# A change to a kernel

A Trainium2 kernel in Tile. Each change is traced through the code before it is run; then its result is given, and at the end why.

## The inputs

The reference program's inputs, by name, type and shape:

~~~text
x: float32 [64, 128, 256]
ctx_1024: float32 [64, 128, 256]
mask_BxSxS2_ik1: int32 [64, 128, 128]
L0_attn_W_attn: float32 [256, 768]
L0_attn_b_attn: float32 [768]
L0_attn_W_proj: float32 [256, 256]
L0_attn_b_proj: float32 [256]
L0_attn_bias_table: float32 [32, 16]
L0_xattn_Wq: float32 [256, 256]
L0_xattn_Wk: float32 [256, 256]
L0_xattn_Wv: float32 [256, 256]
L0_xattn_Wo: float32 [256, 256]
L0_ffn_w_gate: float32 [704, 256]
L0_ffn_w_up: float32 [704, 256]
L0_ffn_w_down: float32 [256, 704]
~~~

## The kernel

This version passes the check below. Lines that stand in the diff are not repeated here, as marked.

~~~python
import math
from contextlib import ExitStack
import concourse.bass as bass
import concourse.tile as tile
from concourse import mybir
# ... lines 6 to 12 stand in the diff
AX = mybir.AxisListType
# ... lines 14 to 160 stand in the diff
        for b in range(GB):
# ... lines 162 to 358 stand in the diff
                    kn = min(P, FF - kt * P)
# ... lines 360 to 409 stand in the diff
    hot = np.zeros((NBUCKET + 1, 255), np.float32)
    for j in range(255):
        d = j - 127
        if d < 0:
            hot[NBUCKET, j] = 1.0
            continue
        b = d
        if d >= max_exact:
            b = max_exact + int(math.log(d / max_exact) / math.log(128 / max_exact) * (NBUCKET - max_exact))
        hot[min(b, NBUCKET - 1), j] = 1.0
    both = np.zeros((NBUCKET + 1, 2, 256), np.float32)
# ... lines 421 to 462 stand in the diff
        "w_up": i["L0_ffn_w_up"],
        "w_down": i["L0_ffn_w_down"],
    }
def kernel(**inputs):
    import numpy as _np
    import concourse.bacc as _bacc
    from concourse.bass_utils import run_bass_kernel_spmd as _run
    nc = _bacc.Bacc("TRN2", target_bir_lowering=False, num_devices=1)
    arrays, args = {}, []
    for name, a in _layout({k: _np.asarray(v) for k, v in inputs.items()}).items():
        a = _np.ascontiguousarray(a)
        arrays[f"in_{name}_dram"] = a
        args.append(nc.dram_tensor(f"in_{name}_dram", a.shape, mybir.dt.from_np(a.dtype), kind="ExternalInput").ap())
    args.append(nc.dram_tensor("out_0_dram", (NB, T, C), F32, kind="ExternalOutput").ap())
    with tile.TileContext(nc) as tc:
        kernel_body(tc, *args)
    r = _run(nc, [arrays], core_ids=[0])
    return r.results[0]["out_0_dram"]
~~~

## The check

Each version is built for the chip and then run in the instruction-level simulator with its race detector on. The run must end, and the outputs must be finite and agree with the reference within bounds. A version can fail by a data race, a semaphore race, a deadlock, NaN or inf, wrong values, a read of memory that it has not written, or a refusal by the build. The simulator fills memory that was never written with NaN and refuses most reads of bytes that still belong to an earlier tile. Tile gives a tile its slot at its first write; tiles of one tag take their slots in the order in which the code first writes them, while other ready work may be reordered; a deadlock over slots is found when the kernel is built.

## Change 1, to the kernel above

~~~diff
--- before.py
+++ after.py
@@ -6,7 +6,9 @@
 from concourse.masks import make_identity
 from concourse._compat import with_exitstack
 F32 = mybir.dt.float32
+F32R = mybir.dt.float32r
 BF16 = mybir.dt.bfloat16
+F16 = mybir.dt.float16
 I32 = mybir.dt.int32
 AF = mybir.ActivationFunctionType
 ALU = mybir.AluOpType
@@ -14,147 +16,109 @@
 P = 128
 NB, T, C = 64, 128, 256
 H, DK = 16, 16
-NHG, NHR = 4, 4
 NBUCKET = 32
 FF = 704
 QB = 16
 GB = 2
 GT = GB * T
+NG = NB // GB
+HB = 4
 NEG = -(2.0**100)
 EPS = 1e-5
 BELOW_ONE = 1.0 - 2.0**-24
 ROUND_C = 1.5 * 2.0**22
 EXP_BITS = 0x7F800000
+LIFT = 12.0 * math.log(2.0)
 WB = 88
 NKD = 6
+NROW = 6 * DK
+NST = 4
 @with_exitstack
 def kernel_body(
     ctx: ExitStack,
     tc: tile.TileContext,
     x, cx, mask, wq1, wk1, wv1, bq1, bk1, bv1, wp1, bp1, table, onehot, flip,
-    wq2, wk2, kone, wv2, wo2, w_gate, w_up, w_down, out,
+    wq2, wk2, wv2, wo2, w_gate, w_up, w_down, out,
 ):
     nc = tc.nc
     PSUM = bass.MemoryType.PSUM
+    DRAM = bass.MemoryType.DRAM
     const = ctx.enter_context(tc.tile_pool(name="const", bufs=1))
-    ps_mm = ctx.enter_context(tc.tile_pool(name="ps_mm", bufs=4, space=PSUM))
+    ps_mm = ctx.enter_context(tc.tile_pool(name="ps_mm", bufs=3, space=PSUM))
     ps_sc = ctx.enter_context(tc.tile_pool(name="ps_sc", bufs=4, space=PSUM))
+    ps_y = ctx.enter_context(tc.tile_pool(name="ps_y", bufs=1, space=PSUM))
+    io = ctx.enter_context(tc.tile_pool(name="io", bufs=2))
+    act = ctx.enter_context(tc.tile_pool(name="act", bufs=2))
+    att = ctx.enter_context(tc.tile_pool(name="att", bufs=2))
+    ff = ctx.enter_context(tc.tile_pool(name="ff", bufs=1))
+    small = ctx.enter_context(tc.tile_pool(name="small", bufs=4))
+    dram = ctx.enter_context(tc.tile_pool(name="dram", bufs=4, space=DRAM))
     def mm_tile(name):
         return ps_mm.tile([P, 512], F32, tag="mm", name=name)
     ident = const.tile([P, P], F32, name="ident")
     make_identity(nc, ident)
     ident_b = const.tile([P, P], BF16, name="ident_b")
     nc.vector.tensor_copy(ident_b, ident)
-    eps_t = const.tile([P, 1], F32, name="eps_t")
-    nc.vector.memset(eps_t, EPS)
-    def load_w(src, name):
-        t = const.tile([P, src.shape[0] // P, src.shape[1]], F32, name=name)
-        nc.sync.dma_start(t, src.rearrange("(c p) n -> p c n", p=P))
-        return t
-    def load_rows(src, name):
-        t = const.tile([P, src.shape[1]], F32, name=name)
+    ident_r = const.tile([P, P], F32R, name="ident_r")
+    nc.vector.tensor_copy(ident_r, ident)
+    mhalf = const.tile([P, GB], F32, name="mhalf")
+    nc.vector.memset(mhalf, -0.5)
+    def split(dst_h, dst_l, src):
+        nc.scalar.copy(dst_h, src)
+        nc.vector.tensor_tensor(dst_l, src, dst_h.bitcast(F32), ALU.subtract)
+    def load_w(src, name, scale=None):
+        st = ff.tile([P, 2, C], F32, tag="hf", bufs=2, name=f"{name}_st")
+        nc.sync.dma_start(st, src.rearrange("(c p) n -> p c n", p=P))
+        if scale is not None:
+            nc.vector.tensor_scalar(st, st, scale, None, ALU.mult)
+        w = const.tile([P, 2, 2, C], F32R, name=name)
+        split(w[:, 0], w[:, 1], st)
+        return w
+    def load_rows(pool, src, name, **kw):
+        t = pool.tile([P, src.shape[1]], F32, name=name, **kw)
         nc.sync.dma_start(t, src.to_broadcast([P, src.shape[1]]))
         return t
     def load_flat(src, name):
         t = const.tile(list(src.shape), F32, name=name)
         nc.sync.dma_start(t, src)
         return t
-    wk2_sb, wv2_sb = load_w(wk2, "wk2_sb"), load_w(wv2, "wv2_sb")
-    wq1_sb, wk1_sb, wv1_sb = load_w(wq1, "wq1_sb"), load_w(wk1, "wk1_sb"), load_w(wv1, "wv1_sb")
-    wp1_sb = load_w(wp1, "wp1_sb")
-    wq2_sb, wo2_sb = load_w(wq2, "wq2_sb"), load_w(wo2, "wo2_sb")
-    bq1_sb, bk1_sb, kone_sb = load_flat(bq1, "bq1_sb"), load_flat(bk1, "bk1_sb"), load_flat(kone, "kone_sb")
-    bv1_sb, bp1_sb = load_rows(bv1, "bv1_sb"), load_rows(bp1, "bp1_sb")
-    NPAD = 3
-    pads = []
-    for i in range(NPAD):
-        t = const.tile([P, NHG, P], F32, name=f"pad{i}")
-        nc.gpsimd.memset(t, 0.0)
-        pads.append(t)
-    def fp4(pool, dst, src, rows, n, tag, nm):
+    bq1_sb, bk1_sb = load_flat(bq1, "bq1_sb"), load_flat(bk1, "bk1_sb")
+    nc.vector.tensor_scalar(bq1_sb, bq1_sb, 1.0 / math.sqrt(DK), None, ALU.mult)
+    bias_q = const.tile([P, H, T], BF16, name="bias_q")
+    bias_k = const.tile([P, 2, H, T], F32R, name="bias_k")
+    wgu = const.tile([P, 2, 2, 2, FF], F32R, name="wgu")
+    wd = const.tile([P, 2, NKD, C], F32R, name="wd")
+    bvp = const.tile([P, C], F32, name="bvp")
+    qst, kst = [], []
+    for i in range(NST):
+        qst.append(const.tile([P, H, T], BF16, name=f"qst{i}"))
+        kst.append(const.tile([P, H, T], BF16, name=f"kst{i}"))
+        nc.gpsimd.memset(kst[i][NROW : NROW + 2], 1.0)
+    def fp4(dst, src, rows, n, nm, half=False, exact=False):
         nb = n // QB
-        amax = pool.tile([P, nb], F32, tag=f"{tag}_amax", name=f"amax_{nm}")[:rows]
-        rec = pool.tile([P, nb], F32, tag=f"{tag}_rec", name=f"rec_{nm}")[:rows]
-        xn = pool.tile([P, n], F32, tag=f"{tag}_xn", name=f"xn_{nm}")[:rows]
-        st = pool.tile([P, n], F32, tag=f"{tag}_st", name=f"st_{nm}")[:rows]
+        amax = small.tile([P, FF // QB], F32, tag="amax", bufs=2, name=f"amax_{nm}")[:rows, :nb]
+        rec = small.tile([P, FF // QB], F32, tag="rec", bufs=2, name=f"rec_{nm}")[:rows, :nb]
+        xn = ff.tile([P, FF], F32, tag="xn", name=f"xn_{nm}")[:rows, :n]
+        st = ff.tile([P, FF], F32, tag="st", name=f"st_{nm}")[:rows, :n]
+        f = 0.5 if half else 1.0
         def blk(ap):
             return ap.rearrange("p (b k) -> p b k", k=QB)
         def bcast(ap):
             return ap.unsqueeze(2).to_broadcast([rows, nb, QB])
         nc.vector.tensor_reduce(amax, blk(src), AX.X, ALU.max, apply_absolute_value=True)
-        nc.vector.tensor_scalar(amax, amax, 1.0 / 6.0, 1e-12, ALU.mult, ALU.max)
+        nc.vector.tensor_scalar(amax, amax, f / 6.0, 1e-12, ALU.mult, ALU.max)
         nc.vector.reciprocal(rec, amax)
-        nc.vector.tensor_tensor(blk(xn), blk(src), bcast(rec), ALU.mult)
-        nc.vector.tensor_scalar(xn, xn, BELOW_ONE, None, ALU.mult)
-        nc.vector.tensor_scalar(xn.bitcast(I32), xn.bitcast(I32), 1, None, ALU.bitwise_or)
+        if exact:
+            nc.vector.tensor_tensor(blk(xn), blk(src), bcast(rec), ALU.mult)
+            nc.vector.tensor_scalar(xn, xn, BELOW_ONE, None, ALU.mult)
+            nc.vector.tensor_scalar(xn.bitcast(I32), xn.bitcast(I32), 1, None, ALU.bitwise_or)
+        else:
+            nc.vector.scalar_tensor_tensor(blk(xn), blk(src), f * BELOW_ONE, bcast(rec), ALU.mult, ALU.mult)
         nc.vector.tensor_scalar(st.bitcast(I32), xn.bitcast(I32), EXP_BITS, None, ALU.bitwise_and)
         nc.vector.tensor_scalar(st, st, 1.0, ROUND_C, ALU.max, ALU.mult)
         nc.vector.tensor_tensor(xn, xn, st, ALU.add)
         nc.gpsimd.tensor_tensor(xn, xn, st, ALU.subtract)
         nc.gpsimd.tensor_tensor(blk(dst), blk(xn), bcast(amax), ALU.mult)
-    wgu = const.tile([P, 2, 2, FF], F32, name="wgu")
-    wd = const.tile([P, NKD, C], F32, name="wd")
-    bias_q = const.tile([P, NHR, NHG, T], F32, name="bias_q")
-    bias_k = const.tile([P, NHR, NHG, T], F32, name="bias_k")
-    with tc.tile_pool(name="bprep", bufs=1) as bp, tc.tile_pool(
-        name="bdram", bufs=1, space=bass.MemoryType.DRAM
-    ) as bd:
-        tab_sb = bp.tile([NBUCKET + 1, H], F32, name="tab_sb")
-        nc.scalar.dma_start(tab_sb, table)
-        oh_sb = bp.tile([NBUCKET + 1, 2, 256], F32, name="oh_sb")
-        nc.scalar.dma_start(oh_sb, onehot)
-        flip_sb = bp.tile([P, P], F32, name="flip_sb")
-        nc.scalar.dma_start(flip_sb, flip)
-        line = mm_tile("line")
-        nc.tensor.matmul(line[:H, :], tab_sb, oh_sb.rearrange("b o j -> b (o j)"), start=True, stop=True)
-        line_sb = bp.tile([H, 2, 256], F32, name="line_sb")
-        nc.vector.tensor_copy(line_sb.rearrange("h o j -> h (o j)"), line[:H, :])
-        line_d = bd.tile([H, 2, 256], F32, name="line_d")
-        nc.sync.dma_start(line_d, line_sb)
-        for o, dst in ((0, bias_q), (1, bias_k)):
-            rev = bp.tile([P, NHR, NHG, T], F32, name=f"rev{o}")
-            for r in range(NHR):
-                src = bass.AP(
-                    tensor=line_d.tensor,
-                    offset=line_d.offset + r * 512 + o * 256,
-                    ap=[[1, P], [NHR * 512, NHG], [1, T]],
-                )
-                nc.sync.dma_start(rev[:, r], src)
-            for r in range(NHR):
-                fp = mm_tile(f"fl{o}{r}")
-                nc.tensor.matmul(fp, flip_sb, rev[:, r].rearrange("p g t -> p (g t)"), start=True, stop=True)
-                nc.scalar.copy(dst[:, r].rearrange("p g t -> p (g t)"), fp)
-    with tc.tile_pool(name="wprep", bufs=1) as wpool:
-        for m, src in ((0, w_gate), (1, w_up)):
-            wn = wpool.tile([P, 8, C], F32, tag="wn", name=f"wn{m}")
-            wf = wn.rearrange("p a k -> p (a k)")
-            nc.scalar.dma_start(wn[:WB], src.rearrange("(a p) k -> p a k", p=WB))
-            fp4(wpool, wf[:WB], wf[:WB], WB, 8 * C, "w", f"w{m}")
-            for a in range(8):
-                tp = mm_tile(f"wt{m}{a}")
-                for k in range(2):
-                    nc.tensor.transpose(tp[:, k * P : k * P + WB], wn[:WB, a, k * P : (k + 1) * P], ident[:WB, :WB])
-                nc.scalar.copy(
-                    wgu[:, :, m, a * WB : (a + 1) * WB],
-                    tp[:, : 2 * P].rearrange("p (k n) -> p k n", k=2)[:, :, :WB],
-                )
-        wn = wpool.tile([P, 2, FF], F32, tag="wn", name="wnd")
-        wf = wn.rearrange("p a k -> p (a k)")
-        nc.scalar.dma_start(wn, w_down.rearrange("(a p) k -> p a k", p=P))
-        fp4(wpool, wf, wf, P, 2 * FF, "w", "wd")
-        for kt in range(NKD):
-            kn = min(P, FF - kt * P)
-            tp = mm_tile(f"wdt{kt}")
-            for a in range(2):
-                nc.tensor.transpose(tp[:kn, a * P : (a + 1) * P], wn[:, a, kt * P : kt * P + kn], ident)
-            nc.scalar.copy(wd[:kn, kt, :], tp[:kn, :C])
-    io = ctx.enter_context(tc.tile_pool(name="io", bufs=2))
-    act = ctx.enter_context(tc.tile_pool(name="act", bufs=2))
-    qk = ctx.enter_context(tc.tile_pool(name="qk", bufs=3))
-    att = ctx.enter_context(tc.tile_pool(name="att", bufs=2))
-    ff = ctx.enter_context(tc.tile_pool(name="ff", bufs=2))
-    small = ctx.enter_context(tc.tile_pool(name="small", bufs=4))
-    n_pad = [0]
     def layernorm(src, nm):
         st = small.tile([P, GB, 6], F32, tag="bn", name=f"bn_{nm}")
         mv = small.tile([P, GB, 2], F32, tag="mv", name=f"mv_{nm}")
@@ -162,197 +126,286 @@
             nc.vector.bn_stats(st[:, b], src[:, b])
             nc.vector.bn_aggr(mv[:, b], st[:, b])
         rs = small.tile([P, GB], F32, tag="rs", name=f"rs_{nm}")
-        nc.scalar.activation(rs, mv[:, :, 1], AF.Sqrt, bias=eps_t)
-        nc.vector.reciprocal(rs, rs)
-        xn = act.tile([P, GB, C], F32, tag="xn", name=f"ln_{nm}")
-        for b in range(GB):
-            nc.vector.tensor_scalar(
-                xn[:, b], src[:, b], mv[:, b, 0:1], rs[:, b : b + 1], ALU.subtract, ALU.mult
+        nc.vector.tensor_scalar(rs, mv[:, :, 1], EPS, None, ALU.add)
+        nc.gpsimd.tensor_tensor(rs, rs, mhalf, ALU.pow)
+        ln = act.tile([P, GB, C], F32, tag="ln", name=f"ln_{nm}")
+        for b in range(GB):
+            nc.vector.tensor_scalar(ln[:, b], src[:, b], mv[:, b, 0:1], rs[:, b : b + 1], ALU.subtract, ALU.mult)
+        return ln
+    def transposed(src, nm):
+        tp = mm_tile(f"tp_{nm}").rearrange("p (c t) -> p c t", c=2)
+        for b in range(GB):
+            for c in range(2):
+                nc.tensor.transpose(tp[:, c, b * T : (b + 1) * T], src[:, b, c * P : (c + 1) * P], ident)
+        dst = act.tile([P, 2, 2, GT], F32R, tag="xT", name=f"xT_{nm}")
+        split(dst[:, 0], dst[:, 1], tp)
+        return dst
+    def dense(dst, lhs, rhs, nk=2):
+        n = 0
+        for i in range(nk):
+            for a, b in ((0, 0), (0, 1), (1, 0)):
+                nc.tensor.matmul(dst, lhs(a, i), rhs(b, i), start=(n == 0), stop=(n == 3 * nk - 1))
+                n += 1
+    def heads_t(srcT, w, nm, bias=None):
+        pp = mm_tile(f"pp_{nm}").rearrange("p (c t) -> p c t", c=2)
+        for t in range(2):
+            dense(
+                pp[:, t],
+                lambda a, i: w[:, a, i, t * P : (t + 1) * P],
+                lambda a, i: srcT[:, a, i],
             )
-        return xn
-    def transposed(src, tag, nm):
-        dst = act.tile([P, 2, GT], F32, tag=tag, name=f"tr_{nm}")
-        for c in range(2):
-            tp = mm_tile(f"tp_{nm}_{c}")
-            for b in range(GB):
-                nc.tensor.transpose(tp[:, b * T : (b + 1) * T], src[:, b, c * P : (c + 1) * P], ident)
-            nc.scalar.copy(dst[:, c], tp[:, :GT])
+        parts = act.tile([P, 3, 2, GT], BF16, tag="parts", name=f"parts_{nm}")
+        rest = act.tile([P, 2, GT], F32, tag="rest", bufs=1, name=f"rest_{nm}")
+        if bias is None:
+            nc.scalar.copy(parts[:, 0], pp)
+            nc.vector.tensor_tensor(rest, pp, parts[:, 0], ALU.subtract)
+        else:
+            for t in range(2):
+                nc.scalar.activation(parts[:, 0, t], pp[:, t], AF.Identity, bias=bias[:, t : t + 1])
+                nc.vector.scalar_tensor_tensor(
+                    rest[:, t], pp[:, t], bias[:, t : t + 1], parts[:, 0, t], ALU.add, ALU.subtract
+                )
+        nc.scalar.copy(parts[:, 1], rest)
+        nc.gpsimd.tensor_tensor(parts[:, 2], rest, parts[:, 1], ALU.subtract)
+        dd = dram.tile([GB, 3, C, T], BF16, tag="dd", name=f"dd_{nm}", bufs=8)
+        for a in range(3):
+            nc.sync.dma_start(
+                dd[:, a].rearrange("b (t p) k -> p t b k", p=P),
+                parts[:, a].rearrange("p t (b k) -> p t b k", b=GB),
+            )
+        return dd
+    def values(srcT, w, nm):
+        dst = act.tile([P, GB, H, 3 * DK + 1], BF16, tag="v", bufs=3, name=f"v_{nm}")
+        nc.gpsimd.memset(dst[:, :, :, 3 * DK :], 1.0)
+        for b in range(GB):
+            vp = mm_tile(f"vp_{nm}_{b}")[:, :C]
+            dense(vp, lambda a, i: srcT[:, a, i, b * T : (b + 1) * T], lambda a, i: w[:, a, i])
+            v3 = vp.rearrange("p (h d) -> p h d", d=DK)
+            lo, hi, mi = (dst[:, b, :, i * DK : (i + 1) * DK] for i in range(3))
+            rest = act.tile([P, H, DK], F32, tag="vrest", bufs=1, name=f"vrest_{nm}_{b}")
+            nc.scalar.copy(hi, v3)
+            nc.vector.tensor_tensor(rest, v3, hi, ALU.subtract)
+            nc.scalar.copy(mi, rest)
+            nc.gpsimd.tensor_tensor(lo, rest, mi, ALU.subtract)
         return dst
-    def heads_t(srcT, w, tag, nm, bias=None, scale=None):
-        dst = qk.tile([P, NHG, GT], F32, tag=tag, name=f"{tag}_{nm}")
-        for g in range(NHG):
-            pp = mm_tile(f"pp_{tag}_{nm}_{g}")[:, :GT]
-            for c in range(2):
-                nc.tensor.matmul(pp, w[:, c, g * P : (g + 1) * P], srcT[:, c], start=(c == 0), stop=(c == 1))
-            if bias is None:
-                nc.scalar.mul(dst[:, g], pp, scale)
-            elif scale is None:
-                nc.scalar.activation(dst[:, g], pp, AF.Identity, bias=bias[:, g : g + 1])
-            else:
-                nc.vector.tensor_scalar(dst[:, g], pp, bias[:, g : g + 1], scale, ALU.add, ALU.mult)
-        return dst
-    def values(srcT, w, nm, bias=None):
-        dst = qk.tile([P, GB, H, DK + 1], F32, tag="v", name=f"v_{nm}")
-        nc.gpsimd.memset(dst[:, :, :, DK : DK + 1], 1.0)
-        for b in range(GB):
-            vp = mm_tile(f"vp_{nm}_{b}")
-            for c in range(2):
-                nc.tensor.matmul(vp[:, :C], srcT[:, c, b * T : (b + 1) * T], w[:, c], start=(c == 0), stop=(c == 1))
-            v3 = vp[:, :C].rearrange("p (h d) -> p h d", d=DK)
-            if bias is None:
-                nc.scalar.copy(dst[:, b, :, :DK], v3)
-            else:
-                nc.vector.tensor_tensor(
-                    dst[:, b, :, :DK], v3, bias.rearrange("p (h d) -> p h d", d=DK), ALU.add
+    n_unit = [0]
+    class Attention:
+        def __init__(self, b, dq, dk, v, w, resid, nm, nmask=None):
+            self.b, self.v, self.nm, self.nmask, self.w, self.resid = b, v, nm, nmask, w, resid
+            self.q, self.k = qst[n_unit[0] % NST], kst[n_unit[0] % NST]
+            n_unit[0] += 1
+            qd = dq[b].rearrange("a (d h) k -> (a d) (h k)", h=H)
+            kd = dk[b].rearrange("a (d h) k -> (a d) (h k)", h=H)
+            row = 0
+            for n in (3, 2, 1):
+                nc.sync.dma_start(self.q[row : row + n * DK].rearrange("r h k -> r (h k)"), qd[: n * DK])
+                row += n * DK
+            row = 0
+            for a in (0, 0, 0, 1, 1, 2):
+                nc.sync.dma_start(
+                    self.k[row : row + DK].rearrange("r h k -> r (h k)"), kd[a * DK : (a + 1) * DK]
                 )
-        return dst
-    def scores(lhs, rhs, b, nm, nmask=None, transposed_out=False, rhs_local=False):
-        cols = slice(b * T, (b + 1) * T)
-        banks = [ps_sc.tile([P, NHG, T], F32, tag="sc", name=f"sc_{nm}_{r}") for r in range(NHR)]
-        for g in range(NHG):
-            for r in range(NHR):
-                rows = slice(32 * r, 32 * r + 32)
-                nc.tensor.matmul(
-                    banks[r][:, g],
-                    lhs[rows, g, cols],
-                    rhs[rows, g, :] if rhs_local else rhs[rows, g, cols],
-                    start=(nmask is None or g == 0),
-                    stop=(nmask is None),
-                    skip_group_check=nmask is not None,
-                )
-        if nmask is not None:
-            for r in range(NHR):
-                m, i4 = nmask[:, b], ident_b
-                l, rr = (m, i4) if transposed_out else (i4, m)
-                nc.tensor.matmul(
-                    banks[r],
-                    l,
-                    rr.unsqueeze(1).to_broadcast([P, NHG, T]),
-                    start=False,
-                    stop=True,
-                    skip_group_check=True,
-                )
-        return banks
-    class Attention:
-        def __init__(self, b, qT, kT, v, w, resid, dst, nm, nmask=None):
-            self.b, self.qT, self.kT, self.v, self.nm, self.nmask = b, qT, kT, v, nm, nmask
-            self.w, self.resid, self.dst = w, resid, dst
+                row += DK
         def maxima(self):
-            self.pad = pads[n_pad[0] % NPAD]
-            n_pad[0] += 1
-            banks = scores(self.qT, self.kT, self.b, f"{self.nm}a", self.nmask)
-            for r in range(NHR):
-                src = banks[r]
+            nm = self.nm
+            neg = small.tile([P, H], F32, tag="neg", bufs=2, name=f"neg_{nm}")
+            for g in range(H // HB):
+                bank = ps_sc.tile([P, HB, T], F32, tag="sc", name=f"sa_{nm}_{g}")
+                if self.nmask is not None:
+                    nc.tensor.matmul(
+                        bank,
+                        ident_b,
+                        self.nmask[:, self.b].unsqueeze(1).to_broadcast([P, HB, T]),
+                        start=True, stop=False, skip_group_check=True,
+                    )
+                for r in range(HB):
+                    h = g * HB + r
+                    nc.tensor.matmul(
+                        bank[:, r],
+                        self.q[:NROW, h],
+                        self.k[:NROW, h],
+                        start=(self.nmask is None),
+                        stop=True, skip_group_check=True,
+                    )
                 if self.nmask is None:
-                    src = att.tile([P, NHG, T], F32, tag="sb", name=f"sb_{self.nm}_{r}")
-                    nc.vector.tensor_tensor(src, banks[r], bias_q[:, r], ALU.add)
-                nc.vector.tensor_reduce(self.pad[:, :, 32 * r : 32 * r + 1], src, AX.X, ALU.max, negate=True)
+                    for r in range(HB):
+                        h = g * HB + r
+                        junk = att.tile([P, T], BF16, tag="junk", name=f"junk_{nm}_{h}")
+                        nc.vector.tensor_tensor_reduce(
+                            junk, bank[:, r], bias_q[:, h], op0=ALU.add, op1=ALU.max,
+                            scale=1.0, scalar=NEG, accum_out=neg[:, h : h + 1],
+                        )
+                else:
+                    nc.vector.tensor_reduce(neg[:, g * HB : (g + 1) * HB], bank, AX.X, ALU.max)
+            two = small.tile([P, 2, H], BF16, tag="two", bufs=2, name=f"two_{nm}")
+            nc.vector.tensor_scalar(neg, neg, -1.0, LIFT, ALU.mult, ALU.add)
+            nc.vector.tensor_copy(two[:, 0], neg)
+            nc.vector.tensor_tensor(two[:, 1], neg, two[:, 0], ALU.subtract)
+            tp = mm_tile(f"tm_{nm}").bitcast(BF16)[: 2 * H, :P]
+            nc.tensor.transpose(tp, two.rearrange("p a h -> p (a h)"), ident_b)
+            twoT = small.tile([2 * H, P], BF16, tag="twoT", bufs=2, name=f"twoT_{nm}")
+            nc.scalar.copy(twoT, tp)
+            dm = dram.tile([2 * H, T], BF16, tag="dm", name=f"dm_{nm}")
+            nc.sync.dma_start(dm, twoT)
+            nc.sync.dma_start(
+                self.q[NROW : NROW + 2].rearrange("r h k -> r (h k)"),
+                dm.rearrange("(a h) k -> a (h k)", a=2),
+            )
         def exps(self):
-            pt = mm_tile(f"pt_{self.nm}")
-            for g in range(NHG):
-                nc.tensor.transpose(pt[:, g * T : (g + 1) * T], self.pad[:, g], ident)
-            qa = att.tile([P, NHG, T], F32, tag="qa", name=f"qa_{self.nm}")
-            nc.vector.tensor_tensor(
-                qa,
-                pt.rearrange("p (g t) -> p g t", g=NHG),
-                self.qT[:, :, self.b * T : (self.b + 1) * T],
-                ALU.add,
-            )
-            banks = scores(self.kT, qa, self.b, f"{self.nm}b", self.nmask, transposed_out=True, rhs_local=True)
-            self.pr = att.tile([P, NHR, NHG, T], F32, tag="pr", name=f"pr_{self.nm}")
-            for r in range(NHR):
-                src = banks[r]
+            nm = self.nm
+            self.y = ps_y.tile([P, H, DK + 1], F32, tag="y", name=f"yp_{nm}")
+            for g in range(H // HB):
+                bank = ps_sc.tile([P, HB, T], F32, tag="sc", name=f"sb_{nm}_{g}")
+                hs = slice(g * HB, (g + 1) * HB)
                 if self.nmask is None:
-                    src = self.pr[:, r]
-                    nc.vector.tensor_tensor(src, banks[r], bias_k[:, r], ALU.add)
-                nc.scalar.activation(self.pr[:, r], src, AF.Exp)
+                    for a in range(2):
+                        nc.tensor.matmul(
+                            bank, ident_r, bias_k[:, a, hs], start=(a == 0), stop=False, skip_group_check=True
+                        )
+                else:
+                    nc.tensor.matmul(
+                        bank,
+                        self.nmask[:, self.b],
+                        ident_b.unsqueeze(1).to_broadcast([P, HB, T]),
+                        start=True, stop=False, skip_group_check=True,
+                    )
+                for r in range(HB):
+                    h = g * HB + r
+                    nc.tensor.matmul(
+                        bank[:, r], self.k[: NROW + 2, h], self.q[: NROW + 2, h],
+                        start=False, stop=True, skip_group_check=True,
+                    )
+                pr = att.tile([P, HB, T], F32, tag="pr", name=f"pr_{nm}_{g}")
+                nc.scalar.activation(pr, bank, AF.Exp)
+                ph = att.tile([P, HB, T], F16, tag="ph", bufs=3, name=f"ph_{nm}_{g}")
+                pl = att.tile([P, HB, T], F16, tag="pl", bufs=3, name=f"pl_{nm}_{g}")
+                nc.scalar.copy(ph, pr)
+                nc.gpsimd.tensor_tensor(pl, pr, ph, ALU.subtract)
+                for r in range(HB):
+                    h = g * HB + r
+                    vv = self.v[:, self.b, h]
+                    lo, hi, mi, mi1 = (vv[:, i * DK : (i + 1) * DK] for i in (0, 1, 2, 2))
+                    y = self.y[:, h]
+                    one = vv[:, 3 * DK :]
+                    seq = [
+                        (y[:, :DK], ph, lo), (y[:, :DK], ph, hi), (y, ph, vv[:, 2 * DK :]),
+                        (y[:, :DK], pl, hi), (y, pl, vv[:, 2 * DK :]),
+                    ]
+                    for n, (o, l, m) in enumerate(seq):
+                        nc.tensor.matmul(
+                            o, l[:, r], m, start=(h == 0 and n == 0), stop=(n == 4), skip_group_check=True
+                        )
         def output(self):
-            yp = mm_tile(f"yp_{self.nm}")
-            y3 = yp[:, : H * (DK + 1)].rearrange("p (h d) -> p h d", d=DK + 1)
-            for g in range(NHG):
-                for r in range(NHR):
-                    h = 4 * g + r
-                    nc.tensor.matmul(y3[:, h], self.pr[:, r, g], self.v[:, self.b, h], start=True, stop=True)
-            rden = small.tile([P, H], F32, tag="rden", name=f"rden_{self.nm}")
-            nc.vector.reciprocal(rden, y3[:, :, DK])
-            y = att.tile([P, C], F32, tag="y", name=f"y_{self.nm}")
+            nm = self.nm
+            rden = small.tile([P, H], F32, tag="rden", bufs=2, name=f"rden_{nm}")
+            nc.vector.reciprocal(rden, self.y[:, :, DK])
+            y = att.tile([P, C], F32, tag="y", bufs=1, name=f"y_{nm}")
             nc.vector.tensor_tensor(
                 y.rearrange("p (h d) -> p h d", d=DK),
-                y3[:, :, :DK],
+                self.y[:, :, :DK],
                 rden.unsqueeze(2).to_broadcast([P, H, DK]),
                 ALU.mult,
             )
-            tp = mm_tile(f"yt_{self.nm}")
+            tp = mm_tile(f"yt_{nm}")[:, :C]
             for c in range(2):
                 nc.tensor.transpose(tp[:, c * P : (c + 1) * P], y[:, c * P : (c + 1) * P], ident)
-            yT = att.tile([P, 2, T], F32, tag="yT", name=f"yT_{self.nm}")
-            nc.scalar.copy(yT.rearrange("p c t -> p (c t)"), tp[:, :C])
-            po = mm_tile(f"po_{self.nm}")
-            for c in range(2):
-                nc.tensor.matmul(po[:, :C], yT[:, c], self.w[:, c], start=(c == 0), stop=(c == 1))
-            nc.vector.tensor_tensor(self.dst, po[:, :C], self.resid, ALU.add)
-    NG = NB // GB
-    x1s, x2s = {}, {}
+            yT = att.tile([P, 2, 2, T], F32R, tag="yT", bufs=1, name=f"yT_{nm}")
+            split(yT[:, 0], yT[:, 1], tp.rearrange("p (c t) -> p c t", c=2))
+            po = mm_tile(f"po_{nm}")[:, :C]
+            dense(po, lambda a, i: yT[:, a, i], lambda a, i: self.w[:, a, i])
+            nc.vector.tensor_tensor(self.resid, po, self.resid, ALU.add)
+    tab_sb = small.tile([NBUCKET + 1, H], F32, name="tab_sb", bufs=1)
+    nc.scalar.dma_start(tab_sb, table)
+    oh_sb = ff.tile([NBUCKET + 1, 2, 256], F32, tag="hf", bufs=2, name="oh_sb")
+    nc.scalar.dma_start(oh_sb, onehot)
+    flip_sb = att.tile([P, P], F32, tag="y", bufs=1, name="flip_sb")
+    nc.scalar.dma_start(flip_sb, flip)
+    line = mm_tile("line")
+    nc.tensor.matmul(line[:H, :], tab_sb, oh_sb.rearrange("b o j -> b (o j)"), start=True, stop=True)
+    line_sb = ff.tile([H, 2, 256], F32, tag="hf", bufs=2, name="line_sb")
+    nc.vector.tensor_copy(line_sb.rearrange("h o j -> h (o j)"), line[:H, :])
+    line_d = dram.tile([H, 2, 256], F32, name="line_d", bufs=1)
+    nc.scalar.dma_start(line_d, line_sb)
+    for o in range(2):
+        for g in range(H // HB):
+            rev = ff.tile([P, HB, T], F32, tag="hf", bufs=2, name=f"rev{o}{g}")
+            src = bass.AP(
+                tensor=line_d.tensor,
+                offset=line_d.offset + g * HB * 512 + o * 256,
+                ap=[[1, P], [512, HB], [1, T]],
+            )
+            nc.scalar.dma_start(rev, src)
+            fp = mm_tile(f"fl{o}{g}")
+            nc.tensor.matmul(fp, flip_sb, rev.rearrange("p g t -> p (g t)"), start=True, stop=True)
+            fp = fp.rearrange("p (g t) -> p g t", g=HB)
+            hs = slice(g * HB, (g + 1) * HB)
+            if o == 0:
+                nc.scalar.copy(bias_q[:, hs], fp)
+            else:
+                split(bias_k[:, 0, hs], bias_k[:, 1, hs], fp)
+    xgs, ctxs = {}, {}
+    def load(gi):
+        bs = slice(gi * GB, (gi + 1) * GB)
+        xg = xgs[gi] = io.tile([P, GB, C], F32, tag="xg", bufs=5, name=f"xg{gi}")
+        nc.sync.dma_start(xg, x[bs].rearrange("b t d -> t b d"))
     def self_units(gi):
+        xg = xgs[gi]
+        lnT = transposed(layernorm(xg, f"a{gi}"), f"a{gi}")
+        dq = heads_t(lnT, wq1_sb, f"aq{gi}", bq1_sb)
+        dk = heads_t(lnT, wk1_sb, f"ak{gi}", bk1_sb)
+        v = values(lnT, wv1_sb, f"a{gi}")
+        nc.gpsimd.tensor_tensor(xg, xg, bvp.unsqueeze(1).to_broadcast([P, GB, C]), ALU.add)
+        return [Attention(b, dq, dk, v, wp1_sb, xg[:, b], f"a{gi}_{b}") for b in range(GB)]
+    def cross_keys(gi):
         bs = slice(gi * GB, (gi + 1) * GB)
-        xg = io.tile([P, GB, C], F32, tag="xg", name=f"xg{gi}")
-        nc.sync.dma_start(xg, x[bs].rearrange("b t d -> t b d"))
-        lnT = transposed(layernorm(xg, f"a{gi}"), "lnT", f"a{gi}")
-        qT = heads_t(lnT, wq1_sb, "qT", f"a{gi}", bq1_sb, 1.0 / math.sqrt(DK))
-        kT = heads_t(lnT, wk1_sb, "kT", f"a{gi}", bk1_sb)
-        v = values(lnT, wv1_sb, f"a{gi}", bv1_sb)
-        xb = act.tile([P, GB, C], F32, tag="xb", bufs=3, name=f"xb{gi}")
-        nc.gpsimd.tensor_tensor(xb, xg, bp1_sb.unsqueeze(1).to_broadcast([P, GB, C]), ALU.add)
-        x1 = x1s[gi] = act.tile([P, GB, C], F32, tag="x1", bufs=3, name=f"x1_{gi}")
-        return [Attention(b, qT, kT, v, wp1_sb, xb[:, b], x1[:, b], f"a{gi}_{b}") for b in range(GB)]
-    def cross_units(gi):
-        bs = slice(gi * GB, (gi + 1) * GB)
-        cg = io.tile([P, GB, C], F32, tag="cg", name=f"cg{gi}")
+        cg = io.tile([P, GB, C], F32, tag="cg", bufs=1, name=f"cg{gi}")
         nc.sync.dma_start(cg, cx[bs].rearrange("b t d -> t b d"))
-        mg = io.tile([P, GB, T], I32, tag="mg", name=f"mg{gi}")
+        mg = io.tile([P, GB, T], I32, tag="mg", bufs=1, name=f"mg{gi}")
         nc.sync.dma_start(mg, mask[bs].rearrange("b t s -> t b s"))
         nm = act.tile([P, GB, T], BF16, tag="nm", name=f"nm{gi}")
         nc.vector.tensor_scalar(nm, mg, 0.0, NEG, ALU.is_equal, ALU.mult)
-        cT = transposed(cg, "cT", f"c{gi}")
-        kT = heads_t(cT, wk2_sb, "kT", f"c{gi}", kone_sb)
+        cT = transposed(cg, f"c{gi}")
+        dk = heads_t(cT, wk2_sb, f"ck{gi}")
         v = values(cT, wv2_sb, f"c{gi}")
-        x1 = x1s.pop(gi)
-        lnT = transposed(layernorm(x1, f"c{gi}"), "lnT", f"d{gi}")
-        qT = heads_t(lnT, wq2_sb, "qT", f"c{gi}", scale=1.0 / math.sqrt(DK))
-        x2 = x2s[gi] = act.tile([P, GB, C], F32, tag="x2", bufs=3, name=f"x2_{gi}")
-        return [Attention(b, qT, kT, v, wo2_sb, x1[:, b], x2[:, b], f"c{gi}_{b}", nm) for b in range(GB)]
+        ctxs[gi] = (nm, dk, v)
+    def cross_units(gi):
+        xg = xgs[gi]
+        nm, dk, v = ctxs.pop(gi)
+        lnT = transposed(layernorm(xg, f"c{gi}"), f"d{gi}")
+        dq = heads_t(lnT, wq2_sb, f"cq{gi}")
+        return [Attention(b, dq, dk, v, wo2_sb, xg[:, b], f"c{gi}_{b}", nm) for b in range(GB)]
     def ffn(gi):
         bs = slice(gi * GB, (gi + 1) * GB)
-        x2 = x2s.pop(gi)
-        ln = layernorm(x2, f"f{gi}")
+        xg = xgs.pop(gi)
+        ln = layernorm(xg, f"f{gi}")
         lnf = ln.rearrange("p b d -> p (b d)")
-        fp4(ff, lnf, lnf, P, GB * C, "q", f"x{gi}")
+        fp4(lnf, lnf, P, GB * C, f"x{gi}")
+        xT = transposed(ln, f"f{gi}")
         yield
-        xT = transposed(ln, "fT", f"f{gi}")
         hfs = []
         for b in range(GB):
-            cols = slice(b * T, (b + 1) * T)
-            hf = ff.tile([P, FF], F32, tag="hf", name=f"hf{gi}_{b}", bufs=3)
+            hf = ff.tile([P, FF], F32, tag="hf", bufs=2, name=f"hf{gi}_{b}")
             for half in range(2):
                 nn = slice(half * (FF // 2), (half + 1) * (FF // 2))
-                gp = mm_tile(f"gp{gi}_{b}_{half}")
-                up = mm_tile(f"up{gi}_{b}_{half}")
+                gp = mm_tile(f"gp{gi}_{b}_{half}")[:, : FF // 2]
+                up = mm_tile(f"up{gi}_{b}_{half}")[:, : FF // 2]
                 for m, dst in ((0, gp), (1, up)):
-                    for c in range(2):
-                        nc.tensor.matmul(
-                            dst[:, : FF // 2], xT[:, c, cols], wgu[:, c, m, nn], start=(c == 0), stop=(c == 1)
-                        )
-                nc.scalar.activation(hf[:, nn], gp[:, : FF // 2], AF.Silu)
-                nc.vector.tensor_tensor(hf[:, nn], up[:, : FF // 2], hf[:, nn], ALU.mult)
+                    dense(
+                        dst,
+                        lambda a, i: xT[:, a, i, b * T : (b + 1) * T],
+                        lambda a, i: wgu[:, a, i, m, nn],
+                    )
+                th = ff.tile([P, FF // 2], F32, tag="th", name=f"th{gi}_{b}_{half}")
+                nc.scalar.activation(th, gp, AF.Tanh, scale=0.5)
+                nc.vector.scalar_tensor_tensor(hf[:, nn], th, 1.0, gp, ALU.add, ALU.mult)
+                nc.vector.tensor_tensor(hf[:, nn], up, hf[:, nn], ALU.mult)
+            fp4(hf, hf, P, FF, f"h{gi}_{b}", half=True)
             hfs.append(hf)
-        yield
-        for b in range(GB):
-            fp4(ff, hfs[b], hfs[b], P, FF, "q", f"h{gi}_{b}")
-        yield
-        og = io.tile([P, GB, C], F32, tag="og", name=f"og{gi}")
+            yield
         for b in range(GB):
             hf = hfs[b]
-            hT = ff.tile([P, NKD, T], F32, tag="hT", name=f"hT{gi}_{b}")
+            hT = ff.tile([P, 2, NKD - 1, T], F32R, tag="hT", name=f"hT{gi}_{b}")
+            hE = ff.tile([P, T], F32R, tag="hE", name=f"hE{gi}_{b}")
             for k0, k1 in ((0, 4), (4, NKD)):
                 tp = mm_tile(f"ht{gi}_{b}_{k0}")
                 for kt in range(k0, k1):
@@ -360,50 +413,117 @@
                     nc.tensor.transpose(
                         tp[:kn, (kt - k0) * T : (kt - k0 + 1) * T], hf[:, kt * P : kt * P + kn], ident
                     )
-                if k0 == 0:
-                    nc.scalar.copy(hT[:, 0:4].rearrange("p k t -> p (k t)"), tp)
-                else:
-                    nc.scalar.copy(hT[:, 4], tp[:, :T])
-                    nc.scalar.copy(hT[:64, 5], tp[:64, T : 2 * T])
-            po = mm_tile(f"dp{gi}_{b}")
+                kf = min(k1, NKD - 1)
+                tf = tp[:, : (kf - k0) * T].rearrange("p (k t) -> p k t", t=T)
+                split(hT[:, 0, k0:kf], hT[:, 1, k0:kf], tf)
+                if k1 == NKD:
+                    te = tp[:64, T : 2 * T]
+                    nc.scalar.copy(hE[:64], te)
+                    nc.vector.tensor_tensor(hE[64:], te, hE[:64].bitcast(F32), ALU.subtract)
+            po = mm_tile(f"dp{gi}_{b}")[:, :C]
+            dense_n = [(hT[:, a, i], wd[:, w, i]) for i in range(NKD - 1) for a, w in ((0, 0), (0, 1), (1, 0))]
+            dense_n += [(hE, wd[:, 0, NKD - 1]), (hE, wd[:, 1, NKD - 1])]
+            for n, (l, r) in enumerate(dense_n):
+                nc.tensor.matmul(po, l, r, start=(n == 0), stop=(n == len(dense_n) - 1))
+            nc.vector.tensor_tensor(xg[:, b], po, xg[:, b], ALU.add)
+            if b == GB - 1:
+                nc.scalar.dma_start(out[bs].rearrange("b t d -> t b d"), xg)
+            yield
+    def prep_ffn():
+        for m, src in ((0, w_gate), (1, w_up)):
+            for a0 in range(0, 8, 2):
+                wn = ff.tile([P, FF], F32, tag="hf", bufs=2, name=f"wn{m}{a0}")[:WB, : 2 * C]
+                w3 = wn.rearrange("p (a k) -> p a k", a=2)
+                nc.scalar.dma_start(
+                    w3, src[a0 * WB : (a0 + 2) * WB].rearrange("(a p) k -> p a k", p=WB)
+                )
+                fp4(wn, wn, WB, 2 * C, f"w{m}{a0}", exact=True)
+                tp = mm_tile(f"wt{m}{a0}").rearrange("p (k a n) -> p k a n", k=2, a=2)
+                for a in range(2):
+                    for k in range(2):
+                        nc.tensor.transpose(tp[:, k, a, :WB], w3[:, a, k * P : (k + 1) * P], ident[:WB, :WB])
+                for a in range(2):
+                    nn = slice((a0 + a) * WB, (a0 + a + 1) * WB)
+                    split(wgu[:, 0, :, m, nn], wgu[:, 1, :, m, nn], tp[:, :, a, :WB])
+        nc.vector.memset(wd[64:, 1, NKD - 1].bitcast(F32), 0.0)
+        for a in range(2):
+            wn = ff.tile([P, FF], F32, tag="hf", bufs=2, name=f"wnd{a}")
+            nc.scalar.dma_start(wn, w_down[a * P : (a + 1) * P])
+            fp4(wn, wn, P, FF, f"wd{a}", exact=True)
+            nn = slice(a * P, (a + 1) * P)
             for kt in range(NKD):
                 kn = min(P, FF - kt * P)
-                nc.tensor.matmul(po[:, :C], hT[:kn, kt], wd[:kn, kt], start=(kt == 0), stop=(kt == NKD - 1))
-            nc.vector.tensor_tensor(og[:, b], po[:, :C], x2[:, b], ALU.add)
-        nc.scalar.dma_start(out[bs].rearrange("b t d -> t b d"), og)
-        yield
-    def turns():
-        for m in range(NG + 1):
-            mine = self_units(m) if m < NG else [None] * GB
-            theirs = [None] * GB
-            for b in range(GB):
-                yield mine[b]
-                if b == 0 and m >= 1:
-                    theirs = cross_units(m - 1)
-                yield theirs[b]
-        for _ in range(3):
-            yield None
-    def steps():
-        for gi in range(NG):
-            for _ in ffn(gi):
-                yield gi
-    FIRST_FFN = 4 * GB + 2
-    assert GB == 2
-    line_up = [None] * 3
-    feed, ffn_steps = turns(), steps()
-    for n in range(2 * GB * (NG + 1) + 3):
-        if line_up[-2]:
-            line_up[-2].exps()
-        if line_up[-3]:
-            line_up[-3].output()
-        if n >= FIRST_FFN:
-            next(ffn_steps)
-        unit = next(feed)
-        if unit:
-            unit.maxima()
-        line_up.append(unit)
-    for _ in ffn_steps:
-        pass
+                tp = mm_tile(f"wdt{a}{kt}")[:kn, :P]
+                nc.tensor.transpose(tp, wn[:, kt * P : kt * P + kn], ident)
+                split(wd[:kn, 0, kt, nn], wd[:kn, 1, kt, nn], tp)
+                if kn < P:
+                    nc.scalar.copy(wd[64:, 0, kt, nn], tp)
+    load(0)
+    wq1_sb = load_w(wq1, "wq1_sb", 1.0 / math.sqrt(DK))
+    wk1_sb, wv1_sb = load_w(wk1, "wk1_sb"), load_w(wv1, "wv1_sb")
+    def bias_out():
+        bv = small.tile([P, 2], F32, bufs=1, name="bv_sb")
+        nc.scalar.dma_start(bv, bv1)
+        wf = ff.tile([P, 2, C], F32, tag="hf", bufs=2, name="wp_f")
+        nc.sync.dma_start(wf, wp1.rearrange("(c p) n -> p c n", p=P))
+        bp = load_rows(att, bp1, "bp_sb", tag="y", bufs=1)
+        tp = mm_tile("bvp_ps")[:, :C]
+        for c in range(2):
+            nc.tensor.matmul(
+                tp, bv[:, c : c + 1].to_broadcast([P, P]), wf[:, c], start=(c == 0), stop=(c == 1)
+            )
+        nc.vector.tensor_tensor(bvp, tp, bp, ALU.add)
+    bias_out()
+    sched = {}
+    def at(n, f):
+        sched.setdefault(n, []).append(f)
+    units = {}
+    LAST = 4 * NG + 16
+    for gi in range(NG):
+        n0 = 4 * gi
+        for b in range(GB):
+            units[n0 + b] = ("a", gi, b)
+            units[n0 + 6 + b] = ("c", gi, b)
+    made = {}
+    def make(kind, gi):
+        made[kind, gi] = self_units(gi) if kind == "a" else cross_units(gi)
+    wp1_sb = load_w(wp1, "wp1_sb")
+    make("a", 0)
+    wk2_sb, wv2_sb = load_w(wk2, "wk2_sb"), load_w(wv2, "wv2_sb")
+    wq2_sb, wo2_sb = load_w(wq2, "wq2_sb", 1.0 / math.sqrt(DK)), load_w(wo2, "wo2_sb")
+    live = {}
+    ffns = {}
+    for n in range(LAST):
+        for k in (2,):
+            if n - k in live:
+                live.pop(n - k).output()
+        if n - 1 in live:
+            live[n - 1].exps()
+        fg = (n - 10) // 4
+        if n >= 10 and 0 <= fg < NG:
+            if fg not in ffns:
+                ffns[fg] = ffn(fg)
+            next(ffns[fg], None)
+        if n in units:
+            kind, gi, b = units[n]
+            live[n] = made[kind, gi][b]
+            live[n].maxima()
+        gi, r = n // 4, n % 4
+        if r == 0 and gi + 1 < NG:
+            load(gi + 1)
+        if r == 1 and gi + 1 < NG:
+            make("a", gi + 1)
+        if r == 2 and gi < NG:
+            cross_keys(gi)
+        if r == 3 and gi < NG:
+            pass
+        if n == 2:
+            prep_ffn()
+        if r == 0 and 1 <= gi <= NG:
+            make("c", gi - 1)
+    for f in ffns.values():
+        for _ in f:
+            pass
 def _buckets():
     import numpy as np
     max_exact = NBUCKET // 2
@@ -421,42 +541,30 @@
     both[:, 0, :255] = hot[:, ::-1]
     both[:, 1, :255] = hot
     return both
-def _padded_heads(w):
-    import numpy as np
-    o = np.zeros(w.shape[:-1] + (NHG, NHR, 32), w.dtype)
-    o[..., 1 : 1 + DK] = w.reshape(w.shape[:-1] + (NHG, NHR, DK))
-    return o
+def _by_dim(w):
+    return w.reshape(w.shape[:-1] + (H, DK)).swapaxes(-1, -2).reshape(w.shape)
 def _layout(i):
     import numpy as np
     wa, ba = i["L0_attn_W_attn"], i["L0_attn_b_attn"]
-    def cols(w):
-        return _padded_heads(w).reshape(w.shape[0], NHG * P)
-    def rows(b, one=False):
-        o = _padded_heads(b)
-        if one:
-            o[..., 0] = 1.0
-        return np.ascontiguousarray(o.reshape(NHG, P).T)
     table = np.full((NBUCKET + 1, H), NEG, np.float32)
     table[:NBUCKET] = i["L0_attn_bias_table"]
-    zero = np.zeros((C,), np.float32)
     return {
         "x": i["x"],
         "cx": i["ctx_1024"],
         "mask": i["mask_BxSxS2_ik1"],
-        "wq1": cols(wa[:, :C]),
-        "wk1": cols(wa[:, C : 2 * C]),
+        "wq1": _by_dim(wa[:, :C]),
+        "wk1": _by_dim(wa[:, C : 2 * C]),
         "wv1": wa[:, 2 * C :],
-        "bq1": rows(ba[:C]),
-        "bk1": rows(ba[C : 2 * C], one=True),
-        "bv1": ba[2 * C :].reshape(1, C),
+        "bq1": _by_dim(ba[:C]).reshape(2, P).T,
+        "bk1": _by_dim(ba[C : 2 * C]).reshape(2, P).T,
+        "bv1": ba[2 * C :].reshape(2, P).T,
         "wp1": i["L0_attn_W_proj"],
         "bp1": i["L0_attn_b_proj"].reshape(1, C),
         "table": table,
         "onehot": _buckets(),
         "flip": np.eye(P, dtype=np.float32)[::-1],
-        "wq2": cols(i["L0_xattn_Wq"].T),
-        "wk2": cols(i["L0_xattn_Wk"].T),
-        "kone": rows(zero, one=True),
+        "wq2": _by_dim(i["L0_xattn_Wq"].T),
+        "wk2": _by_dim(i["L0_xattn_Wk"].T),
         "wv2": i["L0_xattn_Wv"].T,
         "wo2": i["L0_xattn_Wo"].T,
         "w_gate": i["L0_ffn_w_gate"],
~~~

### Trace

1. Hunks in order.
 - Header and constants: F32R and F16, NG = 64/2 = 32, NST = 4, LIFT. `ps_mm` goes from 4 to 3 buffers; new `ps_y` (1) and DRAM pool.
 - Weights become split hi/lo F32R tiles. `qst`/`kst` are four fixed staging buffers in `const`. `fp4` uses shared `ff` tags.
 - `layernorm` uses GpSimd `pow`. `heads_t` goes through DRAM; `values` holds three bf16 parts.
 - `Attention` is rewritten, loading its staging in `__init__`.
 - `xg` has 5 buffers and is updated in place. `ffn` is a generator using tag `hf`, 2 buffers, with yields moved.
 - `prep_ffn` is new; a numbered loop replaces `turns`/`steps`.
 - Host layout: `_by_dim`, `bv1` reshaped.

2. PSUM space. `ps_mm` 3, `ps_sc` 4 ([P,4,128] F32 = 2048 B) and `ps_y` 1 ([P,16,17] F32 = 1088 B, one bank) make 8 banks. That fits exactly.

3. SBUF space per partition.
 - const: eight weights × 4096 = 32768, staging 8 × 4096 = 32768, wgu 22528, wd 12288, bias_k 16384, bias_q 4096, bvp 1024, idents 1280; about 123136.
 - io: 10240 + 2048 + 1024 = 13312.
 - act: 4096 + 8192 + 6144 + 2048 + 9408 + 1024 + 1024 = 31936.
 - att: 512 + 4096 + 3072 + 3072 + 1024 + 2048 = 13824.
 - ff: 2816 + 2816 + 5632 + 1408 + 5120 + 512 = 18304. small: about 2000.
 - The total is about 202500 B, some 198 KiB against about 208 KiB usable, so roughly 10 KiB remain.

4. Does the one start in `self.y` lose sums? `start=(h == 0 and n == 0)` clears the bank's bits once. The Trainium skill's page on PSUM says that a matmul without `first_mm` overwrites where the bit is clear and adds where it is set. Head h's columns are first touched with clear bits, and the denominator column is first touched at n = 2 by `vv[:, 2 * DK :]`, also clear. The sums are right.

5. Score banks. In the unmasked `maxima`, each `bank[:, r]` has start=True and a single matmul; clearing bits keeps earlier data. In `exps` the bias or mask matmul starts the whole bank and heads add onto it. Both are sound.

6. The down projection's short tile: `hE[:64]` gets hi, `hE[64:]` gets lo; `wd[64:, 0]` duplicates hi and `wd[64:, 1, NKD - 1]` is zeroed by the memset before the splits write `:64`. All 128 rows are written: hi·hi + lo·hi, then hi·lo + lo·0. Right.

7. Staging rotation. Units are numbered at `make`: a0 takes 0,1; a1 (made at n=1) takes 2,3; c0 (n=4) takes 0,1; a2 (n=5) takes 2,3. Unit a1_1 sits at n=5: `live[n].maxima()` then, `live[n - 1].exps()` at n=6. Between them, at the end of n=5, `make("a", gi + 1)` builds a2, whose `__init__` DMAs overwrite rows 0..95 of `qst[3]` and `kst[3]`. These are fixed const tiles, not rotated ones, so dependencies follow code order: the exps of a1_1 read a2_1's q and k, while rows 96 and 97 carry a1_1's maxima. For g = 2 the same slots 2,3 collide at n=9, and so on for later groups that have a successor. For the c units, c0_1 is at n=7 and its exps run at the start of n=8, before c1 is made at the end of n=8; those are clean. This is a value fault for batch b=1 of self-attention in groups 1 to 30.

8. Now the `ffn` generator: how many segments does it have? Yields stand after `xT = transposed(...)`, inside the first `for b` after `hfs.append(hf)` (two), and inside the second `for b` (two). That is five segments: LN; hf b0; hf b1; down b0; down b1 with the out DMA.

9. How many `next` calls does each get? `fg = (n - 10) // 4`, one `next(ffns[fg], None)` per n. Group 0 gets n = 10, 11, 12, 13: four. At n=14 fg is 1. A middle group, 15, gets n = 70..73; the last, 31, gets 134..137. Each stops after down b0. The fifth segment is issued only by `for f in ffns.values(): for _ in f: pass`, after the whole loop.

10. What stays held? `hf0_1` is read by the transposes of segment five, at the end of the code. Tag `hf` has two slots. At n=15 `hf1_0` can reuse the slot of `hf0_0`, whose transposes were at n=13. At n=16 `hf1_1` needs the slot of `hf0_1`, whose last readers come after the loop.

11. Can those late readers be moved ahead? They write `mm_tile(f"ht0_1_0")`, tag `mm`. Tiles of one tag are first written in code order, so that tile comes after the `mm` tiles of every loop step, including n=16's later ones. Among these are the `ht1_0_*` transposes at n=17, which read `hf1_0`, and n=18's `hf2_0` work. Group 1's down b1 transposes also read `hf1_1`, and group 2's `hf2_0` comes after `hf1_1` in the tag's order, with its own `mm` readers preceding `ht0_1_0`. So `hf1_1` waits for `ht0_1_0`, and `ht0_1_0` waits for `mm` tiles that need `hf2_0`, which waits for `hf1_1`. The cycle closes on any schedule.

12. A second cycle of the same origin: tag `xg` has 5 buffers, and `xg0` is last used by the final segment's `out` DMA. `load(5)`, issued at n=16, needs its slot, while group 5's transposes precede the tail in `mm` order. This is independent confirmation.

13. Remaining: F16 `ph` against bf16 `v` in one matmul. The Trainium skill does not say that this pair is refused, and neither operand is fp32. GpSimd `pow` reads SBUF only. GpSimd subtractions read `rest`, `pr`, `ph` and other SBUF tiles, never PSUM.

14. Ranking. The slot cycle is certain and is found when the kernel is built, before any value is computed; the staging overwrite of step 7 would otherwise give wrong values or an F16 overflow. An operand refusal while instructions are traced is the remaining competitor. The expected first failure is a deadlock over the `hf` (and `xg`) slots.

Verdict before the run: it deadlocks (chance of passing: 3 in 100).

### Result

The version deadlocked.

~~~text
DeadlockException: Deadlock detected!
Tile xg5_4727 (needed by I-4728, InstDMACopy from kernel.py::350) is waiting for a slot of tag 'xg' of pool 'io' (bufs=5); all of that tag's slots are held by xg0_173, xg1_406, xg2_1309, xg3_2336, xg4_3514.
Tile cg5_6592 (needed by I-6593, InstDMACopy from kernel.py::362) is waiting for a slot of tag 'cg' of pool 'io' (bufs=1); all of that tag's slots are held by cg4_5379.
Tile mg6_7807 (needed by I-7808, InstDMACopy from kernel.py::364) is waiting for a slot of tag 'mg' of pool 'io' (bufs=1); all of that tag's slots are held by mg5_6594.
Tile nm5_6596 (needed by I-6597, InstTensorScalarPtr from kernel.py::366) is waiting for a slot of tag 'nm' of pool 'act' (bufs=2); all of that tag's slots are held by nm3_4170, nm4_5383.
Tile hf1_1_4613 (needed by I-4630, InstTensorScalarPtr from kernel.py::400) is waiting for a slot of tag 'hf' of pool 'ff' (bufs=2); all of that tag's slots are held by hf0_1_3400, hf1_0_4376.
Tile up1_1_1_4633 (needed by I-4640, InstMatmult from kernel.py::147) is waiting for a slot of tag 'mm' of pool 'ps_mm' (bufs=3); all of that tag's slots are held by gp1_1_0_4614, gp1_1_1_4632, up1_1_0_4615.
Tile th1_1_1_4646 (needed by I-4647, InstActivation from kernel.py::399) is waiting for a slot of tag 'th' of pool 'ff' (bufs=1); all of that tag's slots are held by th1_1_0_4628.
Tile v_c4_5416 (needed by I-5417, InstMemset from kernel.py::179) is waiting for a slot of tag 'v' of pool 'act' (bufs=3); all of that tag's slots are held by v_a4_3897, v_a5_5110, v_c3_4203.
Tile sa_a4_1_0_4977 (needed by I-4978, InstMatmult from kernel.py::223) is waiting for a slot of tag 'sc' of pool 'ps_sc' (bufs=4); all of that tag's slots are held by sb_a4_0_0_4809, sb_a4_0_1_4842, sb_a4_0_2_4875, sb_a4_0_3_4908.
If the tiles on a line above must be live at the same time, raise bufs= for their tag or give some of them another tag.
  line 585, in kernel: with tile.TileContext(nc) as tc:
~~~

## Trying a fix

Steps 8 to 12 found it: four `next` calls against five segments leave `xg0` and `hf0_1` holding slots that `xg5` and `hf1_1` await. A fourth call must finish both down projections. Step 7's overwrite of staging also needs `make("a", gi + 1)` after the preceding exps.

~~~diff
--- before.py
+++ after.py
@@ -429,5 +429,4 @@
             if b == GB - 1:
                 nc.scalar.dma_start(out[bs].rearrange("b t d -> t b d"), xg)
-            yield
     def prep_ffn():
         for m, src in ((0, w_gate), (1, w_up)):
@@ -500,4 +499,7 @@
         if n - 1 in live:
             live[n - 1].exps()
+        gi, r = n // 4, n % 4
+        if r == 2 and gi + 1 < NG:
+            make("a", gi + 1)
         fg = (n - 10) // 4
         if n >= 10 and 0 <= fg < NG:
@@ -512,6 +514,4 @@
         if r == 0 and gi + 1 < NG:
             load(gi + 1)
-        if r == 1 and gi + 1 < NG:
-            make("a", gi + 1)
         if r == 2 and gi < NG:
             cross_keys(gi)
~~~

Group 0 now ends at n=13, before `hf1_0` at n=15 and `load(5)` at n=16. Group a2 is built at n=6, after a1_1's exps and before a2_0 at n=8. Tags `v` and `xT` stay within 3 and 2 live tiles, and no tile is added. The deadlock hid every value, so the F16 by BF16 products and the shortened `fp4` rounding remain the main risks. Chance of passing: 77 in 100.

The patched version was refused by the build.

~~~text
ValueError: Unable to balance aps with more than 3 dims for APs dd_aq0_247 and parts_aq0_239 with shapes [128, 2, 2, 128] and [128, 4, 1, 128]; aps [[128, 128], [16384, 2], [98304, 2], [1, 128]] and [[1536, 128], [128, 4], [1, 1], [1, 128]]
  Generated at kernel.py:172
  line 585, in kernel: with tile.TileContext(nc) as tc:
~~~

### A second try, on top of the first

The slot deadlock is gone; a refusal that it hid now shows. The message names `dd_aq0` and `parts_aq0`: the DRAM side steps [128, 128], [16384, 2], [98304, 2], [1, 128], four dimensions for partition, `t`, `b` and `k`. Neither outer stride folds: `b` steps 3·256·128 = 98304, not the run of 128 in `k`, and `t`, which stands outside `b`, steps 16384, not two steps of `b`. The `parts` side, [1536, 128] and a contiguous run, cannot reduce the other, and more than three dimensions are refused. The change set it off with its `"b (t p) k -> p t b k"` copy in `heads_t`, shared by every q and k projection. A repair must drop one dimension and keep the layout that `Attention` reads. Copying each batch separately does so; the other printed copies need at most three.

~~~diff
--- before.py
+++ after.py
@@ -170,8 +170,9 @@
         dd = dram.tile([GB, 3, C, T], BF16, tag="dd", name=f"dd_{nm}", bufs=8)
         for a in range(3):
-            nc.sync.dma_start(
-                dd[:, a].rearrange("b (t p) k -> p t b k", p=P),
-                parts[:, a].rearrange("p t (b k) -> p t b k", b=GB),
-            )
+            for b in range(GB):
+                nc.sync.dma_start(
+                    dd[b, a].rearrange("(t p) k -> p t k", p=P),
+                    parts[:, a, :, b * T : (b + 1) * T],
+                )
         return dd
     def values(srcT, w, nm):
~~~

Each copy now has partition, `t` and `k` on both sides: [128, 128], [16384, 2], [1, 128] against [1536, 128], [256, 2], [1, 128]. The same bytes land at the same places in `dd`, and no tile or slot changes. Copies per projection rise from three to six. No value has been computed yet, so the F16 by BF16 products and the folded factor in `fp4` are still unproved. Chance of passing: 72 in 100.

The patched version passed the check.

The run confirms that the three mended places together build and give correct outputs in the simulator; the patched version was not run on a chip. The patch cures the deadlock, but no run tested the move of `make("a", gi + 1)` alone. It gives up the separate turn for the second down projection and one step of lead for the next self-attention group. By the same count of dimensions the copy could instead have been split over `t`, which no run tried.

## Why change 1 failed

The rule is the stated Tile ordering. Tiles of one tag are first written in code order, so a reader left to the drain loop cannot write its `mm` tile early to free a slot. Before the change, `steps()` ran all groups' `ffn` segments in one chain, one per turn until the loop ended and the last three after it. A leftover segment would have come next, so none fell behind later groups.

The runs also showed a second fault. By the message after the first try, a DMA copy whose two sides cannot be matched in three dimensions is refused by the build. Before the change, `heads_t` wrote its result straight into an SBUF tile by ScalarE or VectorE, and no such copy existed.

On a chip. The build stops while the instructions are being ordered, so no program exists and nothing reaches a chip.

The trace in hindsight. The forecast was right. Steps 8 to 11 decided it. Step 11 is false in "n=18's `hf2_0` work": n=18 runs group 2's layernorm segment, and `hf2_0` comes at n=19; the cycle stands. Step 7's overwrite was mended in the first try, but no run showed it by itself. Step 14's "F16 overflow" was a guess. Step 1 noted that `heads_t` goes through DRAM, but no step counted the dimensions of that copy, which was refused next. The mixed F16 and bf16 operands of step 13 are settled, for the check, by the patched version, which keeps them and passed.

To carry over. When work is spread over a generator advanced a fixed number of times per group, count its `yield`s against those calls, and check whether leftover segments drained at the end still hold rotating slots that later groups need. For a rearranged DMA copy, count also the dimensions that are left on each side after folding.
